# Output phase rebuilt: larger row tiles, work shared between the Scalar, Vector and Pool engines, weights copied to PSUM, and a hand-ordered software pipeline

A Trainium2 kernel in Tile, reviewed for correctness before it was run.

## The reference

~~~python
import numpy as np
import jax
import jax.numpy as jnp
def _softmax(x, axis=-1):
    return jax.nn.softmax(x, axis=axis)
def _gelu(x):
    return jax.nn.gelu(x, approximate=True)
def _silu(x):
    return jax.nn.silu(x)
def _sigmoid(x):
    return jax.nn.sigmoid(x)
def _layernorm(x, axis=-1, eps=1e-5):
    m = jnp.mean(x, axis=axis, keepdims=True)
    v = jnp.var(x, axis=axis, keepdims=True)
    return (x - m) / jnp.sqrt(v + eps)
def _scatter_add(tgt, idx, src, axis=0):
    return tgt.at[idx].add(src)
def _segment_sum(src, seg, n):
    return jax.ops.segment_sum(src, seg, n)
kernel_name = 'mk_rec_standalone_d1_rec_c7bc2d'
def setup_inputs(seed: int = 0):
    np.random.seed(seed)
    _w = jnp.asarray
    def _rec_inputs():
        import jax
        import jax.numpy as jnp
        _rk = jax.random.key(seed)
        r_xi = -0.00246261 + 1.0015 * jax.random.normal(jax.random.fold_in(_rk, 1), (1024, 39, 16), jnp.float32)
        r_xj = -0.00224831 + 0.998178 * jax.random.normal(jax.random.fold_in(_rk, 2), (1024, 39, 16), jnp.float32)
        return r_xi, r_xj
    r_xi, r_xj = _rec_inputs()
    def _L0_rec_setup():
        import jax, jax.numpy as jnp
        import numpy as np
        B, F0, F1, E, C = (256, 39, 39, 16, 1)
        _ROWS, _COLS = np.tril_indices(F1, k=-1)
        I = _ROWS.shape[0]
        BN_EPS = 1e-05
        key = jax.random.key(seed)
        k1, k2, k3 = jax.random.split(key, 3)
        xi = jax.random.normal(k1, (B, F0, E), dtype=jnp.float32)
        xj = jax.random.normal(k2, (B, F1, E), dtype=jnp.float32)
        bound = float(np.sqrt(6.0 / (E + E)))
        W = jax.random.uniform(k3, (C, E, E), dtype=jnp.float32, minval=-bound, maxval=bound)
        gamma = jnp.ones((I,), dtype=jnp.float32)
        beta = jnp.zeros((I,), dtype=jnp.float32)
        return {'xi': xi, 'xj': xj, 'W': W, 'gamma': gamma, 'beta': beta}
    _L0_rec_all = _L0_rec_setup()
    _L0_rec_in = {k: v for k, v in _L0_rec_all.items() if k in ('W', 'gamma', 'beta', )}
    del _L0_rec_all
    return {
        "r_xi": r_xi,
        "r_xj": r_xj,
        "L0_rec_W": _L0_rec_in["W"],
        "L0_rec_gamma": _L0_rec_in["gamma"],
        "L0_rec_beta": _L0_rec_in["beta"],
    }
def reference(r_xi, r_xj, L0_rec_W, L0_rec_gamma, L0_rec_beta):
    import jax
    import jax.numpy as jnp
    def _L0_rec_ref(xi, xj, W, gamma, beta):
        import jax, jax.numpy as jnp
        import numpy as np
        B, F0, F1, E, C = (256, 39, 39, 16, 1)
        _ROWS, _COLS = np.tril_indices(F1, k=-1)
        I = _ROWS.shape[0]
        BN_EPS = 1e-05
        rows = jnp.asarray(_ROWS)
        cols = jnp.asarray(_COLS)
        cross = xj[:, rows, :, None] * xi[:, cols, None, :]
        mean = jnp.mean(cross, axis=(0, 2, 3), keepdims=True)
        var = jnp.mean(jnp.square(cross - mean), axis=(0, 2, 3), keepdims=True)
        normed = (cross - mean) * jax.lax.rsqrt(var + BN_EPS)
        normed = normed * gamma[None, :, None, None] + beta[None, :, None, None]
        out = normed[:, :, None, :, :] * W[None, None, :, :, :]
        return jnp.transpose(out, (0, 2, 1, 3, 4))
    y = _L0_rec_ref(r_xi, r_xj, L0_rec_W, L0_rec_gamma, L0_rec_beta)
    return y
~~~

## The kernel before

This version passed the check below.

~~~python
from contextlib import ExitStack
import concourse.bass as bass
import concourse.tile as tile
from concourse import mybir
from concourse._compat import with_exitstack
F32 = mybir.dt.float32
AF = mybir.ActivationFunctionType
ALU = mybir.AluOpType
AX = mybir.AxisListType
BN_EPS = 1e-5
VECTOR_ROW = 6
@with_exitstack
def tile_pair_outer_batchnorm(
    ctx: ExitStack,
    tc: tile.TileContext,
    xi: bass.AP,
    xj: bass.AP,
    w: bass.AP,
    gamma: bass.AP,
    beta: bass.AP,
    out: bass.AP,
):
    nc = tc.nc
    P = nc.NUM_PARTITIONS
    NB, F, E = xi.shape
    NT = NB // P
    EE = E * E
    NP = F * (F - 1) // 2
    H0 = (NP + 1) // 2
    halves = ((0, H0), (H0, NP))
    first = [r * (r - 1) // 2 for r in range(F)]
    cpool = ctx.enter_context(tc.tile_pool(name="cpool", bufs=1))
    xi_sb = cpool.tile([P, NT, F, E], F32, name="xi_sb")
    xj_sb = cpool.tile([P, NT, F, E], F32, name="xj_sb")
    w_sb = cpool.tile([P, 1, EE], F32, name="w_sb")
    s_sb = cpool.tile([P, 1, NP, 1], F32, name="s_sb")
    t_sb = cpool.tile([P, NP], F32, name="t_sb")
    xi_v = xi.rearrange("(p t) f e -> p t f e", t=NT)
    xj_v = xj.rearrange("(p t) f e -> p t f e", t=NT)
    out_v = out.rearrange("(p t) o n i j -> p t (o n i j)", t=NT)
    TS = 2
    for t0 in range(0, NT, TS):
        nc.sync.dma_start(xj_sb[:, t0 : t0 + TS], xj_v[:, t0 : t0 + TS])
        nc.scalar.dma_start(xi_sb[:, t0 : t0 + TS], xi_v[:, t0 : t0 + TS])
    with tc.tile_pool(name="stat", bufs=1) as st, tc.tile_pool(
        name="dev", bufs=2
    ) as devp, tc.tile_pool(name="ps", bufs=1, space=bass.MemoryType.PSUM) as psp:
        g_sb = st.tile([P, NP], F32, name="g_sb")
        b_sb = st.tile([P, NP], F32, name="b_sb")
        nc.gpsimd.dma_start(w_sb[:, 0, :], w.rearrange("o i j -> (o i j)").partition_broadcast(P))
        nc.gpsimd.dma_start(g_sb, gamma.partition_broadcast(P))
        nc.gpsimd.dma_start(b_sb, beta.partition_broadcast(P))
        ones = st.tile([P, P], F32, name="ones")
        nc.gpsimd.memset(ones, 1.0 / NB)
        ma = st.tile([P, NT, F, 1], F32, name="ma")
        mb = st.tile([P, NT, F, 1], F32, name="mb")
        va = st.tile([P, NT, F, 1], F32, name="va")
        vb = st.tile([P, NT, F, 1], F32, name="vb")
        for t0 in range(0, NT, TS):
            for x, m, v in ((xj_sb, ma, va), (xi_sb, mb, vb)):
                xs, ms, vs = x[:, t0 : t0 + TS], m[:, t0 : t0 + TS], v[:, t0 : t0 + TS]
                nc.vector.tensor_reduce(ms[:, :, :, 0], xs, AX.X, ALU.add)
                nc.vector.tensor_scalar_mul(ms, ms, 1.0 / E)
                dev = devp.tile([P, TS, F, E], F32, tag="dev", name="dev")
                nc.vector.tensor_tensor(dev, xs, ms.to_broadcast([P, TS, F, E]), ALU.subtract)
                nc.scalar.activation(dev, dev, AF.Square)
                nc.vector.tensor_reduce(vs[:, :, :, 0], dev, AX.X, ALU.add)
                nc.vector.tensor_scalar_mul(vs, vs, 1.0 / E)
        ma, mb, va, vb = (x[:, :, :, 0] for x in (ma, mb, va, vb))
        sa = st.tile([P, NT, F], F32, name="sa")
        sb = st.tile([P, NT, F], F32, name="sb")
        nc.vector.tensor_mul(sb, mb, mb)
        nc.vector.tensor_mul(sa, ma, ma)
        nc.vector.tensor_add(sa, sa, va)
        def pairs(engine, rows, cols, name):
            q = st.tile([P, NT, NP], F32, name=name)
            for r in range(1, F):
                engine.tensor_tensor(
                    q[:, :, first[r] : first[r] + r],
                    rows[:, :, r : r + 1].to_broadcast([P, NT, r]),
                    cols[:, :, 0:r],
                    ALU.mult,
                )
            return q
        def batch_mean(ps, qs, start, stop):
            for k, (q, t) in enumerate((q, t) for q in qs for t in range(NT)):
                for acc, (n0, n1) in zip(ps, halves):
                    nc.tensor.matmul(
                        acc[:, : n1 - n0],
                        ones,
                        q[:, t, n0:n1],
                        start=start and k == 0,
                        stop=stop and k == len(qs) * NT - 1,
                    )
        q_c = pairs(nc.gpsimd, va, sb, "q_c")
        q_a = pairs(nc.vector, ma, mb, "q_a")
        ps_m = [psp.tile([P, 512], F32, name=f"ps_m{h}") for h in range(2)]
        ps_v = [psp.tile([P, 512], F32, name=f"ps_v{h}") for h in range(2)]
        batch_mean(ps_m, [q_a], True, True)
        q_b = pairs(nc.vector, sa, vb, "q_b")
        batch_mean(ps_v, [q_b, q_c], True, False)
        mean = st.tile([P, 1, NP], F32, name="mean")
        for acc, (n0, n1) in zip(ps_m, halves):
            nc.scalar.copy(mean[:, 0, n0:n1], acc[:, : n1 - n0])
        for t in range(NT):
            nc.vector.tensor_sub(q_a[:, t], q_a[:, t], mean[:, 0])
            nc.scalar.activation(q_a[:, t], q_a[:, t], AF.Square)
        batch_mean(ps_v, [q_a], False, True)
        var = st.tile([P, NP], F32, name="var")
        for acc, (n0, n1) in zip(ps_v, halves):
            nc.vector.tensor_scalar_add(var[:, n0:n1], acc[:, : n1 - n0], BN_EPS)
        inv = st.tile([P, NP], F32, name="inv")
        nc.vector.reciprocal(inv, var)
        rstd = st.tile([P, NP], F32, name="rstd")
        nc.scalar.activation(rstd, inv, AF.Sqrt)
        nc.vector.tensor_mul(inv, var, rstd)
        nc.vector.tensor_mul(inv, inv, rstd)
        nc.vector.tensor_scalar(inv, inv, -0.5, 1.5, ALU.mult, ALU.add)
        nc.vector.tensor_mul(rstd, rstd, inv)
        s2 = s_sb[:, 0, :, 0]
        nc.vector.tensor_mul(s2, rstd, g_sb)
        nc.vector.tensor_mul(t_sb, mean[:, 0], s2)
        nc.vector.tensor_sub(t_sb, b_sb, t_sb)
    order = []
    for k in range(1, (F - 1) // 2 + 1):
        order += [k, F - k]
    assert sorted(order) == list(range(1, F))
    rows = ctx.enter_context(tc.tile_pool(name="rows", bufs=4))
    scaled = ctx.enter_context(tc.tile_pool(name="scaled", bufs=2))
    for r in order:
        n0 = first[r]
        nt = max(n for n in (1, 2, 4, 8) if NT % n == 0 and (n == 1 or n * r < F))
        for t0 in range(0, NT, nt):
            xs = scaled.tile([P, nt, r, E], F32, tag="xs", name=f"xs_{r}_{t0}")
            nc.gpsimd.tensor_tensor(
                xs,
                xi_sb[:, t0 : t0 + nt, 0:r, :],
                s_sb[:, :, n0 : n0 + r, :].to_broadcast([P, nt, r, E]),
                ALU.mult,
            )
            y = rows.tile([P, nt, r, E, E], F32, tag="y", name=f"y_{r}_{t0}")
            for t in range(nt):
                if r <= VECTOR_ROW:
                    nc.vector.tensor_tensor(
                        y[:, t],
                        xs[:, t].unsqueeze(2).to_broadcast([P, r, E, E]),
                        xj_sb[:, t0 + t, r : r + 1, :].unsqueeze(3).to_broadcast([P, r, E, E]),
                        ALU.mult,
                    )
                else:
                    for i in range(E):
                        nc.scalar.activation(
                            y[:, t, :, i, :],
                            xs[:, t],
                            AF.Copy,
                            scale=xj_sb[:, t0 + t, r, i : i + 1],
                        )
            y2 = y.rearrange("p t n i j -> p t n (i j)")
            for c in range(r):
                nc.vector.scalar_tensor_tensor(
                    y2[:, :, c, :],
                    y2[:, :, c, :],
                    t_sb[:, n0 + c : n0 + c + 1],
                    w_sb.to_broadcast([P, nt, EE]),
                    ALU.add,
                    ALU.mult,
                )
            nc.sync.dma_start(
                out_v[:, t0 : t0 + nt, n0 * EE : (n0 + r) * EE],
                y.rearrange("p t n i j -> p t (n i j)"),
            )
_INS = ["r_xi", "r_xj", "L0_rec_W", "L0_rec_gamma", "L0_rec_beta"]
_OUTS = [((1024, 1, 741, 16, 16), "float32")]
def kernel(**inputs):
    import numpy as _np
    import concourse.bacc as _bacc
    import concourse.tile as _tile
    from concourse import mybir as _mybir
    from concourse.bass_utils import run_bass_kernel_spmd as _run
    nc = _bacc.Bacc("TRN2", target_bir_lowering=False, num_devices=1)
    arrays, args = {}, []
    for name in _INS:
        a = _np.ascontiguousarray(inputs[name])
        arrays[f"in_{name}_dram"] = a
        args.append(nc.dram_tensor(f"in_{name}_dram", a.shape, _mybir.dt.from_np(a.dtype), kind="ExternalInput").ap())
    for i, (shape, dtype) in enumerate(_OUTS):
        dt = _mybir.dt.from_np(_np.dtype(dtype))
        args.append(nc.dram_tensor(f"out_{i}_dram", shape, dt, kind="ExternalOutput").ap())
    with _tile.TileContext(nc) as tc:
        tile_pair_outer_batchnorm(tc, *args)
    r = _run(nc, [arrays], core_ids=[0])
    got = tuple(r.results[0][f"out_{i}_dram"] for i in range(len(_OUTS)))
    return got[0]
~~~

## The change

The output phase is to be balanced over three engines. Pool takes the last four of the sixteen outer-product rows `i` and about 13 % of the pairs in the finishing step, while ScalarE and VectorE keep the rest. The weights are copied once into PSUM so that VectorE's finishing instruction has only one SBUF tensor input and does not compete with Pool for the shared port. Tiles grow to as many as 76 sample-pairs with two buffers, stores go out in pieces as pairs finish, and a manual order pipelines scaling, products and finishing across tiles.

~~~diff
--- before.py
+++ after.py
@@ -8,8 +8,11 @@
 ALU = mybir.AluOpType
 AX = mybir.AxisListType
 BN_EPS = 1e-5
 VECTOR_ROW = 6
+UNITS = 76
+POOL_I = 4
+POOL_SHARE = 0.13
 @with_exitstack
 def tile_pair_outer_batchnorm(
     ctx: ExitStack,
     tc: tile.TileContext,
@@ -120,56 +123,99 @@
         s2 = s_sb[:, 0, :, 0]
         nc.vector.tensor_mul(s2, rstd, g_sb)
         nc.vector.tensor_mul(t_sb, mean[:, 0], s2)
         nc.vector.tensor_sub(t_sb, b_sb, t_sb)
-    order = []
-    for k in range(1, (F - 1) // 2 + 1):
-        order += [k, F - k]
-    assert sorted(order) == list(range(1, F))
-    rows = ctx.enter_context(tc.tile_pool(name="rows", bufs=4))
+    wpsp = ctx.enter_context(tc.tile_pool(name="wps", bufs=1, space=bass.MemoryType.PSUM))
+    w_dve = wpsp.tile([P, 1, EE], F32, name="w_dve")
+    nc.scalar.copy(w_dve, w_sb)
+    def samples(r):
+        return max(n for n in (1, 2, 4, 8) if NT % n == 0 and (n == 1 or n * r <= UNITS))
+    order = list(range(VECTOR_ROW, F)) + list(range(VECTOR_ROW - 1, 0, -1))
+    tiles = [(r, t0, samples(r)) for r in order for t0 in range(0, NT, samples(r))]
+    rows = ctx.enter_context(tc.tile_pool(name="rows", bufs=2))
     scaled = ctx.enter_context(tc.tile_pool(name="scaled", bufs=2))
-    for r in order:
+    xs_of, y_of = {}, {}
+    def scale_xi(k):
+        r, t0, nt = tiles[k]
         n0 = first[r]
-        nt = max(n for n in (1, 2, 4, 8) if NT % n == 0 and (n == 1 or n * r < F))
-        for t0 in range(0, NT, nt):
-            xs = scaled.tile([P, nt, r, E], F32, tag="xs", name=f"xs_{r}_{t0}")
-            nc.gpsimd.tensor_tensor(
-                xs,
-                xi_sb[:, t0 : t0 + nt, 0:r, :],
-                s_sb[:, :, n0 : n0 + r, :].to_broadcast([P, nt, r, E]),
-                ALU.mult,
-            )
-            y = rows.tile([P, nt, r, E, E], F32, tag="y", name=f"y_{r}_{t0}")
-            for t in range(nt):
-                if r <= VECTOR_ROW:
-                    nc.vector.tensor_tensor(
-                        y[:, t],
-                        xs[:, t].unsqueeze(2).to_broadcast([P, r, E, E]),
-                        xj_sb[:, t0 + t, r : r + 1, :].unsqueeze(3).to_broadcast([P, r, E, E]),
-                        ALU.mult,
-                    )
-                else:
-                    for i in range(E):
-                        nc.scalar.activation(
-                            y[:, t, :, i, :],
-                            xs[:, t],
-                            AF.Copy,
-                            scale=xj_sb[:, t0 + t, r, i : i + 1],
-                        )
-            y2 = y.rearrange("p t n i j -> p t n (i j)")
-            for c in range(r):
-                nc.vector.scalar_tensor_tensor(
-                    y2[:, :, c, :],
-                    y2[:, :, c, :],
-                    t_sb[:, n0 + c : n0 + c + 1],
-                    w_sb.to_broadcast([P, nt, EE]),
-                    ALU.add,
+        xs = scaled.tile([P, nt, r, E], F32, tag="xs", name=f"xs_{r}_{t0}")
+        nc.gpsimd.tensor_tensor(
+            xs,
+            xi_sb[:, t0 : t0 + nt, 0:r, :],
+            s_sb[:, :, n0 : n0 + r, :].to_broadcast([P, nt, r, E]),
+            ALU.mult,
+        )
+        xs_of[k] = xs
+    def products(k):
+        r, t0, nt = tiles[k]
+        xs = xs_of.pop(k)
+        y = rows.tile([P, nt, r, E, E], F32, tag="y", name=f"y_{r}_{t0}")
+        y_of[k] = y
+        for t in range(nt):
+            if r <= VECTOR_ROW:
+                nc.vector.tensor_tensor(
+                    y[:, t],
+                    xs[:, t].unsqueeze(2).to_broadcast([P, r, E, E]),
+                    xj_sb[:, t0 + t, r : r + 1, :].unsqueeze(3).to_broadcast([P, r, E, E]),
                     ALU.mult,
                 )
+                continue
+            for i in range(E):
+                scale = xj_sb[:, t0 + t, r, i : i + 1]
+                if i < E - POOL_I:
+                    nc.scalar.activation(y[:, t, :, i, :], xs[:, t], AF.Copy, scale=scale)
+                else:
+                    nc.gpsimd.tensor_scalar(
+                        y[:, t, :, i, :], xs[:, t], scale, 1.0, ALU.mult, ALU.mult
+                    )
+    def finish(k):
+        r, t0, nt = tiles[k]
+        n0 = first[r]
+        y = y_of.pop(k).rearrange("p t n i j -> p t n (i j)")
+        split = r - (int(r * POOL_SHARE + 0.5) if r > VECTOR_ROW else 0)
+        step = max(1, 16 // nt)
+        def pair(c):
+            nc.vector.scalar_tensor_tensor(
+                y[:, :, c, :],
+                y[:, :, c, :],
+                t_sb[:, n0 + c : n0 + c + 1],
+                w_dve.to_broadcast([P, nt, EE]),
+                ALU.add,
+                ALU.mult,
+            )
+        def store(c0, c1):
             nc.sync.dma_start(
-                out_v[:, t0 : t0 + nt, n0 * EE : (n0 + r) * EE],
-                y.rearrange("p t n i j -> p t (n i j)"),
-            )
+                out_v[:, t0 : t0 + nt, (n0 + c0) * EE : (n0 + c1) * EE],
+                y[:, :, c0:c1, :].rearrange("p t n e -> p t (n e)"),
+            )
+        for c in range(split, r):
+            nc.gpsimd.tensor_scalar(
+                y[:, :, c, :], y[:, :, c, :], t_sb[:, n0 + c : n0 + c + 1], 1.0, ALU.add, ALU.mult
+            )
+        if split < r:
+            nc.gpsimd.tensor_tensor(
+                y[:, :, split:r, :],
+                y[:, :, split:r, :],
+                w_sb.unsqueeze(1).to_broadcast([P, nt, r - split, EE]),
+                ALU.mult,
+            )
+        for c0 in range(0, split, step):
+            c1 = min(c0 + step, split)
+            for c in range(c0, c1):
+                pair(c)
+            store(c0, c1)
+        if split < r:
+            store(split, r)
+    with tc.manual_schedule():
+        scale_xi(0)
+        products(0)
+        scale_xi(1)
+        for k in range(len(tiles)):
+            finish(k)
+            if k + 1 < len(tiles):
+                products(k + 1)
+            if k + 2 < len(tiles):
+                scale_xi(k + 2)
 _INS = ["r_xi", "r_xj", "L0_rec_W", "L0_rec_gamma", "L0_rec_beta"]
 _OUTS = [((1024, 1, 741, 16, 16), "float32")]
 def kernel(**inputs):
     import numpy as _np
~~~

## The check

The check is the build for the chip, then a run in the instruction-level simulator with its race detector on. The run must end, and the outputs must be finite and agree with the reference within bounds. The ways it can end:

A. it passes
B. a data race: two accesses to the same memory (SBUF, PSUM or DRAM) that nothing orders, a PSUM bank conflict among them
C. a semaphore race: a wait that different increments can meet, or an increment or clear that is not ordered with a wait and can change what the wait sees
D. deadlock or hang: instructions wait on each other for ever, whether the build finds the cycle, the simulator stops, or the run times out
E. NaN or inf turns up in an output or on the way
F. wrong values: finite, but they differ from the reference by more than the check allows
G. a read of memory that was never written or still holds another tile's data, or an access out of bounds
H. the build refuses the kernel: no space, an operand or instruction that the hardware rules do not allow, or a check of the builder such as low-precision accumulation
I. the chip stops the program with an error

## The review, before the run

The statistics phase is untouched. Only the part after `t_sb` is new.

**SBUF space (least trusted).**
- `samples(r)` gives at most 76 units: r=38 with nt=2, or r=19 with nt=4. A `y` slot is 76·256·4 = 77,824 B, and two make 155,648 B. That equals the old four slots of 38,912 B.
- `xs` slots are 76·16·4 = 4,864 B, and two make 9,728 B, against 4,864 B before.
- `cpool` holds 2·19,968 + 1,024 + 2·2,976 (padded to 32 B) = 46,912 B.
- The sum is 212,288 B. The Trainium skill's SBUF page gives about 208 KiB usable on trn2, which is 212,992 B. It fits with a few hundred bytes spare, enough for a few small constants. The `stat` and `dev` pools are closed before `rows` opens.

**Slot order.** The trace is scale(0), products(0), scale(1), then finish(k), products(k+1), scale(k+2).
- `y` k+2 is first written in trip k+1. By then finish(k), with all its stores, has been traced.
- `xs` k+2 is first written after products(k), the last reader of `xs` k.
- Every wait therefore points backward in program order on every engine. Two buffers suffice under the fixed order, and no cycle forms.

**PSUM.**
- `w_dve` is 1 KiB in one bank and is written once by `nc.scalar.copy(w_dve, w_sb)`. It is fp32, so the 4-byte write rule holds.
- Its bank may be one that `ps_m` or `ps_v` used. Those tiles are released after their last readers, and Tile orders the copy after that release.
- Afterwards only VectorE reads it, and no matmul remains.
- `scalar_tensor_tensor` has one PSUM tensor input and one SBUF tensor input. The PSUM page of the Trainium skill allows one PSUM tensor input. Pool reads `w_sb`, never `w_dve`.

**Writers of `y`.**
- For r > 6, ScalarE writes i = 0..11 and Pool writes i = 12..15, so all 16 rows are written and the bytes are disjoint. For r ≤ 6, VectorE writes the whole block.
- In `finish`, Pool owns c in [split, r) and VectorE owns [0, split). Each reads what both producers wrote, and Tile's access tracking orders that.
- Pool's `tensor_scalar` followed by its in-place `tensor_tensor` stays on the same partitions, hence on the same Q7 core, and Tile sees the dependency.
- Each store follows its own writers, and slot reuse waits for all stores.

**Coverage.**
- `order` is 6..38 followed by 5..1, so every row appears once.
- `samples(r)` divides 8, so `t0` covers all samples.
- At r=38 five pairs go to Pool and split=33. With step 8 there are five VectorE stores plus one Pool store, covering columns 0..38. At r=7 one pair goes to Pool.
- At r ≤ 6 `split == r`, and the Pool branch and last store are skipped. At r=1, `min(c0 + step, split)` clips correctly.

**Shapes.**
- `y[:, :, c0:c1, :]` flattens contiguously and matches `(n0 + c0) * EE : (n0 + c1) * EE`.
- `w_sb.unsqueeze(1)` is [P,1,1,256], broadcast to [P,nt,r-split,256].
- `scale` and the `t_sb` slice are [P,1] fp32 pointer scalars. An immediate 1.0 beside one is legal.
- All operands start at partition 0, so the VectorE quadrant hazard does not arise.

**Numerics.** Pool computes (xs·xj)·1, then (y+t)·1, then ·W. These are the same fp32 operations as the VectorE path, and the copy of W is exact. No new division or root appears.

**Remaining doubts.** The SBUF margin is thin, and `tc.manual_schedule()` must keep Tile's dependency tracking and slot handling as the normal scheduler does.

Chances: A 78 %, B 4 %, C 1 %, D 5 %, E 1 %, F 2 %, G 1 %, H 7 %, I 1 %.

Forecast: A

## The result

The version passed the check. It also gave the right result on a Trainium2 chip.

## An earlier try

An earlier version of this change was refused by the build:

~~~text
ValueError: I-532: Engine Pool is invalid for TensorScalarPtr instruction. Must be DVE. A scalar_tensor_tensor runs only on the Vector engine (DVE), and the compiler refuses the program. Use nc.vector.scalar_tensor_tensor
  line 224, in kernel: tile_pair_outer_batchnorm(tc, *args)
  line 201, in tile_pair_outer_batchnorm: finish(k)
  line 189, in finish: pair(nc.gpsimd, w_sb, c)
  line 175, in pair: engine.scalar_tensor_tensor(
~~~

From that version to this one:

~~~diff
--- before.py
+++ after.py
@@ -124,7 +124,9 @@
         nc.vector.tensor_mul(s2, rstd, g_sb)
         nc.vector.tensor_mul(t_sb, mean[:, 0], s2)
         nc.vector.tensor_sub(t_sb, b_sb, t_sb)
-    w_dve = w_sb
+    wpsp = ctx.enter_context(tc.tile_pool(name="wps", bufs=1, space=bass.MemoryType.PSUM))
+    w_dve = wpsp.tile([P, 1, EE], F32, name="w_dve")
+    nc.scalar.copy(w_dve, w_sb)
     def samples(r):
         return max(n for n in (1, 2, 4, 8) if NT % n == 0 and (n == 1 or n * r <= UNITS))
     order = list(range(VECTOR_ROW, F)) + list(range(VECTOR_ROW - 1, 0, -1))
@@ -171,12 +173,12 @@
         y = y_of.pop(k).rearrange("p t n i j -> p t n (i j)")
         split = r - (int(r * POOL_SHARE + 0.5) if r > VECTOR_ROW else 0)
         step = max(1, 16 // nt)
-        def pair(engine, w, c):
-            engine.scalar_tensor_tensor(
+        def pair(c):
+            nc.vector.scalar_tensor_tensor(
                 y[:, :, c, :],
                 y[:, :, c, :],
                 t_sb[:, n0 + c : n0 + c + 1],
-                w.to_broadcast([P, nt, EE]),
+                w_dve.to_broadcast([P, nt, EE]),
                 ALU.add,
                 ALU.mult,
             )
@@ -186,23 +188,33 @@
                 y[:, :, c0:c1, :].rearrange("p t n e -> p t (n e)"),
             )
         for c in range(split, r):
-            pair(nc.gpsimd, w_sb, c)
+            nc.gpsimd.tensor_scalar(
+                y[:, :, c, :], y[:, :, c, :], t_sb[:, n0 + c : n0 + c + 1], 1.0, ALU.add, ALU.mult
+            )
+        if split < r:
+            nc.gpsimd.tensor_tensor(
+                y[:, :, split:r, :],
+                y[:, :, split:r, :],
+                w_sb.unsqueeze(1).to_broadcast([P, nt, r - split, EE]),
+                ALU.mult,
+            )
         for c0 in range(0, split, step):
             c1 = min(c0 + step, split)
             for c in range(c0, c1):
-                pair(nc.vector, w_dve, c)
+                pair(c)
             store(c0, c1)
         if split < r:
             store(split, r)
-    scale_xi(0)
-    products(0)
-    scale_xi(1)
-    for k in range(len(tiles)):
-        finish(k)
-        if k + 1 < len(tiles):
-            products(k + 1)
-        if k + 2 < len(tiles):
-            scale_xi(k + 2)
+    with tc.manual_schedule():
+        scale_xi(0)
+        products(0)
+        scale_xi(1)
+        for k in range(len(tiles)):
+            finish(k)
+            if k + 1 < len(tiles):
+                products(k + 1)
+            if k + 2 < len(tiles):
+                scale_xi(k + 2)
 _INS = ["r_xi", "r_xj", "L0_rec_W", "L0_rec_gamma", "L0_rec_beta"]
 _OUTS = [((1024, 1, 741, 16, 16), "float32")]
 def kernel(**inputs):
~~~

## Which parts matter

Each of these was run through the same check:

- the change without its part at lines 124 to 172 (from `order = []`) of the kernel before: passed the check

## Why

**Engine choice decided the earlier try.** That version called `pair(nc.gpsimd, w_sb, c)`, and the build refused it: "A scalar_tensor_tensor runs only on the Vector engine (DVE)". In the present version `pair(c)` calls only `nc.vector.scalar_tensor_tensor`. Pool gets two permitted kinds of instruction instead: for each pair a `nc.gpsimd.tensor_scalar` with the pointer scalar `t_sb[:, n0 + c : n0 + c + 1]`, then one `nc.gpsimd.tensor_tensor` with `w_sb`. The passing build shows that Pool accepts both, the `[P, 1]` scalar included.

**SBUF space.** The largest tile has 76 units, at r=38 with nt=2 and at r=19 with nt=4. Two `y` slots take 155,648 B, two `xs` slots 9,728 B and `cpool` 46,912 B, together 212,288 B. Against about 212,800 B usable, about 500 B remain. With `UNITS` at 80, r=20 and nt=4 would reach 80 units. The same sum would then be 163,840 + 10,240 + 46,912 = 220,992 B, which does not fit (not run).

**Slots.** In trip k the code order is `finish(k)`, `products(k + 1)`, `scale_xi(k + 2)`. Tile k+1 takes the `y` slot of tile k-1. The last readers of that slot are the stores in `finish(k-1)`, one trip earlier in code order. The `xs` of tile k+2 takes the slot of tile k, whose last reader, `products(k)`, also stands earlier. Each waiter therefore comes after its holder.

Running products two tiles ahead of the finish would break this. `products(k+2)` would then stand before `finish(k)` and need the slot that `finish(k)` has yet to free. For tiles with r above 6 Pool has work in both, so under the fixed order the wait could not end there (not run).

**Writers of `y`.** For r above 6, ScalarE writes i = 0 to 11 under `if i < E - POOL_I`, and Pool writes 12 to 15. The finishing step divides the same bytes by pair instead, at `split`. Both finishing engines thus read what both producers wrote. Tile's access tracking orders these crossings, and the race detector reported nothing.

Pool multiplies its pairs by `w_sb` only after adding `t_sb`. `store(split, r)` comes after both, and each `store(c0, c1)` after its own pairs. The ranges [0, split) and [split, r) leave no column out.

**PSUM.** `nc.scalar.copy(w_dve, w_sb)` writes fp32 once into 1 KiB. Afterwards only VectorE reads it, as the single PSUM tensor input of its instruction. Pool keeps `w_sb`, since it cannot read PSUM. Passing `w_dve` to the Pool `tensor_tensor` would have broken that rule (not run). The `ps` pool is closed before `wps` opens, so a bank that both use passes from one to the other through a tile release.

**Numbers.** The extra `1.0, ALU.mult` in Pool's instructions changes no value. Addition of `t_sb` and multiplication by W keep their order on both engines.

**What the evidence leaves open.** The run without lines 124 to 172 leaves out everything but the three new constants, so it adds little to the pass of the kernel before. No run separates the PSUM copy, the Pool share, the larger tiles or `tc.manual_schedule()`. The earlier try had no manual schedule, but it was refused while the code was still being traced, so it does not show whether that line is needed.

## On a chip

The version was also run on a Trainium2 chip and gave the right result, so correctness on that run is not left open. What stays open is the gain: the Trainium skill's SBUF page says a VectorE instruction with two SBUF inputs contends with a Pool instruction that reads SBUF, which is what `w_dve` is meant to avoid in the finishing instruction, but no timing is shown.

## The review in hindsight

The forecast was right. The deciding steps were the SBUF sum of 212,288 B against about 208 KiB and the slot argument that every wait "points backward in program order on every engine". The coverage count of `split` ruled out columns left unfinished or finished twice.

One gap is real. The review called a pointer scalar with "An immediate 1.0 beside one" legal without asking whether Pool may run that instruction. The earlier try failed on exactly that kind of question, with Pool and `scalar_tensor_tensor`; for `tensor_scalar` it was the passing build that settled it.

A small slip: at r=38 the pairs are 0 to 37, not "columns 0..38". It changes nothing. The doubt about `tc.manual_schedule()` was fairly stated as a doubt.

## What to carry to other kernels

When work moves from one engine to another, check each instruction against the new engine's permitted set. Here Pool was refused `scalar_tensor_tensor`, and the same arithmetic passed as `tensor_scalar` followed by `tensor_tensor`. When tiles grow, add up every pool still open, multiplied by its buffers, against the usable SBUF. For a hand-ordered pipeline, write down for each slot its next first write and its last reader, and confirm that the reader stands earlier in the code.
